# A change to a kernel

A Trainium2 kernel in raw Bass for eight cores. Each change is traced through the code before it is run; then its result is given, and at the end why.

## The inputs

From the reference program:

~~~python
kernel_name = 'mk_perceiver_d1_seqx_r2_5f099f'
~~~

The reference program's inputs, by name, type and shape, before any split over the cores:

~~~text
x: float32 [32, 64, 512]
ctx_512: float32 [32, 512, 256]
L0_xattn_Wq: float32 [512, 512]
L0_xattn_bq: float32 [512]
L0_xattn_Wk: float32 [256, 512]
L0_xattn_bk: float32 [512]
L0_xattn_Wv: float32 [256, 512]
L0_xattn_bv: float32 [512]
L0_attn_Wq: float32 [512, 512]
L0_attn_bq: float32 [512]
L0_attn_gq: float32 [512]
L0_attn_betaq: float32 [512]
L0_attn_Wk: float32 [512, 512]
L0_attn_bk: float32 [512]
L0_attn_gk: float32 [512]
L0_attn_betak: float32 [512]
L0_attn_Wv: float32 [512, 512]
L0_attn_bv: float32 [512]
L0_attn_gv: float32 [512]
L0_attn_betav: float32 [512]
L0_attn_Wfq: float32 [512, 512]
L0_attn_bfq: float32 [512]
L0_attn_Wfk: float32 [512, 512]
L0_attn_bfk: float32 [512]
L0_attn_ga: float32 [512]
L0_attn_ba: float32 [512]
L0_attn_W1: float32 [512, 2048]
L0_attn_b1: float32 [2048]
L0_attn_W2: float32 [2048, 512]
L0_attn_b2: float32 [512]
L0_ffn_gate_w: float32 [512, 8]
L0_ffn_experts: float32 [8, 512, 512]
~~~

## The kernel

This version passes the check below. Parts that the changes do not touch are left out, as marked.

~~~python
import concourse.bass as bass
from concourse import mybir
from contextlib import ExitStack
CORES = 8
B, NQ, D = 32, 64, 512
BC = B // CORES
NK, KD = 512, 256
H, DH = 16, 32
MLP = 2048
E, SLOTS = 8, 8
P = 128
TOK = BC * NQ
T = TOK // P
BPT = P // NQ
DC, CC, KC = D // P, KD // P, NK // P
# ... lines 16 to 21 left out
R = T * E
# ... lines 23 to 37 left out
DENSE = E - GATHERED
U_GATHERED = U_EXP + 2 * DENSE
UNITS = U_EXP + 2 * E
# ... lines 41 to 60 left out
COL_WIDTH = len(COLS) * DC + MLP // P + DC * E
# ... lines 62 to 83 left out
    return SPLIT[:SPLIT.index(u) + 1]
def stage_slot(n):
    return n % STAGES
def in_stage(u):
    return stage_slot(SPLIT.index(u))
def second_half(j):
    return stage_slot(len(SPLIT) + j)
def build(nc, d, out):
    fp32 = mybir.dt.float32
    f32r = mybir.dt.float32r
    bf16 = mybir.dt.bfloat16
    u32 = mybir.dt.uint32
    ALU = mybir.AluOpType
    ACT = mybir.ActivationFunctionType
    AX = mybir.AxisListType.X
    PARTS = ((0, 0), (0, 1), (1, 0))
    ctx = ExitStack()
    with ctx:
        def sb(name, shape, dt=fp32):
            return ctx.enter_context(nc.sbuf_tensor(name, shape, dt))
        def sem(name):
            return ctx.enter_context(nc.semaphore(name))
        cst = sb("cst", [P, CONST_WIDTH])
        c = {n: cst[:, a:b] for n, (a, b) in CONST_COLS.items()}
        rows = sb("rows", [P, len(ROWS), D])
        row = {n: rows[:, i, :] for i, n in enumerate(ROWS)}
        cols = sb("cols", [P, COL_WIDTH])
        col = {n: cols[:, i * DC:(i + 1) * DC] for i, n in enumerate(COLS)}
        b1c = cols[:, len(COLS) * DC:len(COLS) * DC + MLP // P]
        gw = cols[:, len(COLS) * DC + MLP // P:COL_WIDTH].rearrange("p (c e) -> p c e", c=DC)
        res = sb("res", [P, T, D])
        xn = sb("xn", [P, T, D])
        bias_raw = xn[:, :, :].rearrange("p t f -> p (t f)")
        bias = sb("bias", [P, 2 * D], f32r)
        quad_of = sb("quad_of", [P, QUADS, P], f32r)
        idle = sb("idle", [P, 512], bf16)
        probs = sb("probs", [P, T, NK])
        pT = sb("pT", [P, T, KC, P])
        stage = sb("stage", [P, STAGES, UNIT])
        ring = sb("ring", [P, RING, 2, UNIT], f32r)
        xT = sb("xT", [P, 2, DC, TOK], f32r)
        G_SLOTS = 4
        gT = sb("gT", [P, G_SLOTS, 2, 2, TOK], f32r)
        oT = sb("oT", [P, 2, CC, TOK], f32r)
        qT = sb("qT", [P, 2, DC, TOK], f32r)
# ... lines 129 to 135 stand in the diff
        ctxT = area[:, HALF:2 * HALF].rearrange("p (c b k) -> p c b k", c=CC, b=BC)
        W = T * D
        at = [0]
        def place(width):
            at[0] += width
            return area[:, at[0] - width:at[0]]
        qn = place(W).rearrange("p (t f) -> p t f", t=T)
        pqT = qn.rearrange("p t f -> p (t f)").rearrange("p (c q) -> p c q", c=DC)
        kv = place(BC * DC * KVW)
        kn = kv[:, 0:W].rearrange("p (t f) -> p t f", t=T)
        kv = kv.rearrange("p (b c w) -> p b c w", b=BC, c=DC)
        sv = place(T * DC * KVW).rearrange("p (t c w) -> p t c w", t=T, c=DC)
        g32 = place(W).rearrange("p (s f q) -> p s f q", s=2, f=2)
        DENSE_PRODUCTS = DENSE * T
        KEPT = DENSE_PRODUCTS - 4
        kept = area[:, 0:KEPT * D].rearrange("p (n f) -> p n f", n=KEPT)
        held = area[:, KEPT * D:KEPT * D + PARTED * UNIT].rearrange("p (j k f) -> p j k f", j=PARTED, k=2)
        tail_at = KEPT * D + PARTED * UNIT
        wonT = area[:, tail_at:tail_at + 2 * T * P].rearrange("p (g t r) -> p g t r", g=2, t=T)
        routedT = area[:, tail_at + 2 * T * P:tail_at + 2 * T * P + DC * T * ROUTED].rearrange("p (k r) -> p k r", k=DC)
        assert tail_at + 2 * T * P + DC * T * ROUTED <= at[0]
        pk = place(W).rearrange("p (t f) -> p t f", t=T)
        y = pk
        on = place(W).rearrange("p (t f) -> p t f", t=T)
        wcode = on[:, 0, 0:T * P].rearrange("p (t s) -> p t s", t=T)
        wgate = on[:, 1, 0:T * P].rearrange("p (t s) -> p t s", t=T)
        lm = place(TOK)
        picks = lm[:, 0:T * P]
        s0kv = place(BC * DC * HC).rearrange("p (b c h) -> p b c h", b=BC, c=DC)
        aT = sb("aT", [P, CC * TOK])
        o32 = aT[:, :].rearrange("p (t c) -> p t c", t=T)
        aT = aT[:, :].rearrange("p (c q) -> p c q", c=CC)
        minus_half = sb("minus_half", [P, 1])
        amax = sb("amax", [P, T, 1])
        abias = sb("abias", [P, T])
        lsum = sb("lsum", [P, T])
        rl = sb("rl", [P, T])
        pm = sb("pm", [P, T, DC, DH])
        phi0 = sb("phi0", [P, DC])
        zero_key = sb("zero_key", [P, DC, HC])
        lneg = sb("lneg", [P, T, 2])
        lsm = sb("lsm", [P, T, 4])
        s0in = sb("s0in", [P, T, BPT * DC])
        den = sb("den", [P, T, DC, HC])
        gates_pad = sb("gates_pad", [P, DH])
        gates = gates_pad[:, 0:R]
# ... lines 182 to 191 left out
        raw_T = xn.rearrange("p t (c q) -> p t c q", c=DC)
# ... lines 193 to 201 left out
        NORMS = ["x", "x1", "q", "k", "v", "o", "y"]
        bn_all = sb("bn_all", [P, len(NORMS), T, 9])
        bn = {n: bn_all[:, i] for i, n in enumerate(NORMS)}
        mv = {n: sb("mv_" + n, [P, T, 2]) for n in NORMS}
        rstd = {n: sb("rstd_" + n, [P, T]) for n in NORMS}
        banks = ctx.enter_context(nc.psum_tensor("banks", [P, 8, 512], fp32))
        col_inv = banks[:, 1, 2 * R:3 * R]
        row_sum = banks[:, 1, 3 * R:3 * R + T]
        XT_BANKS = {"x": (2, 3), "x1": (2, 3), "o": (6, 4), "y": (6, 7)}
        XT_NTH = {"x": 0, "x1": 1, "o": 2, "y": 3}
        GATE_BANK = 0
        RAW_BANK = 1
# ... lines 214 to 233 left out
        def bank(k):
            return banks[:, k, :]
        def two_banks(k):
            return banks[:, k:k + 2, 0:2 * KVW].rearrange("p a (k w) -> p a k w", k=2)
        def split(ap, n):
            return ap.rearrange("p (a b) -> p a b", a=n)
        def bc(ap, n, shape):
            return ap.unsqueeze(n).broadcast_to(shape)
        def chunks(ap):
            return split(ap, 2)
# ... lines 244 to 265 left out
        rstd_ready = {n: sem("rstd_ready_" + n) for n in NORMS}
# ... lines 267 to 271 left out
        gs_mm, raw_mm, raw_ready, mean_ready = (sem(n) for n in ("gs_mm", "raw_mm", "raw_ready", "mean_ready"))
        xn_added, res_ready = [sem(f"xn_added{t}") for t in range(T)], sem("res_ready")
        xT_mm, xT_hi, xT_lo = sem("xT_mm"), sem("xT_hi"), sem("xT_lo")
# ... lines 275 to 279 left out
        x1_ready, x2_ready = sem("x1_ready"), sem("x2_ready")
# ... lines 281 to 289 left out
        gl_mm, gates_ready = sem("gl_mm"), sem("gates_ready")
# ... lines 291 to 318 left out
        def whole(i, j):
            if i == 0:
                return rows[:, 2 * j:2 * j + 2, :] if j < WHOLE else held[:, j - WHOLE]
            return split(stage[:, second_half(j), :], 2)
# ... lines 323 to 327 left out
        def low(eng, u):
            wait_high(eng, u)
            return eng.tensor_tensor(half(u, 1), stage[:, in_stage(u), :], half(u, 0).bitcast(fp32), ALU.subtract)
        block = ctx.enter_context(nc.Block())
        @block.sync
        def _(sp):
# ... lines 334 to 344 left out
            sp.dma_start(res[:, 0, :], d["x"][0]).then_inc(in_x[0], 16)
            sp.dma_start(res[:, 1, :], d["x"][1]).then_inc(in_x[1], 16)
# ... lines 347 to 353 left out
            for t in range(T):
                part = slice(t * HALF // T, (t + 1) * HALF // T)
                sp.dma_start(area[:, part], d["ctx"][:, part]).then_inc(in_ctx[t], 16)
                if t == 0:
                    sp.dma_start(cst[:, P:LATE], d["consts"][:, P:LATE]).then_inc(in_const, 16)
                    sp.wait_ge(xT_mm, T)
# ... lines 360 to 379 left out
            for n, (t, a, b) in enumerate(SCATTERS):
                part = slice(a * WIDTH, b * WIDTH)
                sp.wait_ge(x3_ready, n + 1)
                sp.dma_start(out[t][:, part], res[:, t, part]).then_inc(out_done, 16)
            sp.wait_ge(out_done, 16 * len(SCATTERS))
        @block.gpsimd
        def _(pool):
            count = [0]
            def edge(ins):
                ins.then_inc(pool_chain, 1)
                count[0] += 1
                return count[0]
            def rsqrt(n, t):
                pool.wait_ge(mv_ready[n], t + 1)
                pool.tensor_tensor(rstd[n][:, t:t + 1], mv[n][:, t, 1:2], minus_half[:, :], ALU.pow)\
                    .then_inc(rstd_ready[n], 1)
# ... lines 396 to 401 left out
            def quads():
                pool.wait_ge(in_const, 16)
                for q in range(QUADS):
                    pool.tensor_scalar(quad_of[:, q, :], c["ones"], c["block_mask"][:, P + q:P + q + 1], None, ALU.mult)\
                        .then_inc(quads_ready, 1)
            def add_norm(t):
                pool.wait_ge(norm_ready["x1"], t + 1)
                pool.tensor_tensor(res[:, t, :], res[:, t, :], xn[:, t, :], ALU.add).then_inc(xn_added[t], 1)
            v = edge(pool.memset(minus_half[:, :], -0.5))
# ... lines 411 to 416 left out
            pool.tensor_tensor(bk_pair[:, :, 1], col["x_bk"], bk_pair[:, :, 0].bitcast(fp32), ALU.subtract).then_inc(vec_pairs, 1)
# ... lines 418 to 425 left out
            def residual(t):
                pool.wait_ge(norm_ready["o"], t + 1)
                pool.wait_ge(xn_added[t], 1)
                pool.tensor_tensor(res[:, t, :], res[:, t, :], on[:, t, :], ALU.add).then_inc(res_ready, 1)
# ... lines 430 to 454 left out
        def _(act):
            done = [0]
            def highs(upto):
                upto = split_upto(min(upto, U_GATHERED - 1))[1:]
                for u in upto[done[0]:]:
# ... lines 460 to 462 left out
                    act.copy(half(u, 0), stage[:, in_stage(u), :]).then_inc(hi_split, 1)
                done[0] = max(done[0], len(upto))
            def high_halves(dst, t, bk, mm, nth, ready):
                act.wait_ge(mm, nth)
                for i in range(2):
                    act.copy(dst[:, 0, 2 * i:2 * i + 2, tile_cols(t)], split(bank(bk), DC)[:, 2 * i:2 * i + 2, :])\
                        .then_inc(ready, 1)
            def norm_high(n, t):
                high_halves(xT, t, XT_BANKS[n][t], xT_mm, XT_NTH[n] * T + t + 1, xT_hi)
# ... lines 472 to 475 left out
            act.copy(bk_pair[:, :, 0], col["x_bk"]).then_inc(vec_high, 1)
# ... lines 477 to 485 left out
            act.copy(aT, banks[:, XK_BANKS, 0:TOK]).then_inc(aT_ready, 1)
# ... lines 487 to 490 left out
            def probs_copy(t):
                act.wait_ge(pT_mm, t + 1)
                act.copy(pT[:, t], split(bank(2 + t), KC)).then_inc(pT_ready, 1)
# ... lines 494 to 497 left out
            def attended_high(t):
                act.wait_ge(oT_mm, t + 1)
                act.copy(oT[:, 0, :, tile_cols(t)], split(bank(2 + t)[:, 0:CC * P], CC)).then_inc(oT_hi, 1)
# ... lines 501 to 539 left out
                    ins = act.activation(halves[:, o, :], halves[:, o, :], ACT.Tanh, bias=col["bfq"][:, f:f + 1])
                ins.then_inc(tanh_q, 1)
                act.wait_ge(tanh_q, u + 1)
                act.activation(pqT[:, 2 * u:2 * u + 2, :], halves, ACT.Identity, bias=1.0).then_inc(pq_ready, 1)
            def second_blocks(t):
                act.wait_ge(kv_mm, t + 1)
                for h in range(HC):
                    act.activation(kv[:, t * BPT + 1, :, h * DH:(h + 1) * DH].rearrange("p (a k) w -> p a k w", a=2),
                                   two_banks(KV_PAIRS[t][1])[:, :, :, h * DH:(h + 1) * DH], ACT.Copy,
                                   scale=c["block_mask"][:, P + h:P + h + 1]).then_inc(kv_block, 1)
            def attended_T(t):
                act.wait_ge(xn_added[t], 1)
                act.wait_ge(xT_mm, XT_NTH["o"] * T + t + 1)
                for i in range(2):
                    act.copy(raw_T[:, t, 2 * i:2 * i + 2], split(bank(XT_BANKS["o"][t]), DC)[:, 2 * i:2 * i + 2]).then_inc(a32_ready, 1)
            queries_high(0)
            highs(12)
            keys_high(0)
            highs(13)
            queries_high(1)
            highs(11)
            probe_exp(0)
            key_features(0)
            keys_high(1)
            highs(U_W1[3])
            query_features(0)
            second_blocks(0)
            probe_exp(1)
            highs(U_W1[3] + 1)
            query_features(1)
            highs(U_W1[3] + 2)
            key_features(1)
            attended_T(0)
            second_blocks(1)
            norm_high("o", 0)
            highs(U_W1[3] + 4)
            attended_T(1)
            norm_high("o", 1)
            highs(STAGES + U_FK + 1)
            for u in range(MLP_UNITS):
                act.wait_ge(unit_mm, finished(U_W1[u]))
                if u >= 2:
                    act.wait_ge(g_ready, u - 1)
                for o in range(2):
                    f = 2 * u + o
                    ins = act.activation(g32[:, u % 2, o, :], bank(H1_BANKS[u % 4])[:, o * TOK:(o + 1) * TOK], ACT.Gelu,
# ... lines 586 to 598 stand in the diff
                wait_expert(act, e, t)
                act.copy(kept[:, n, :], bank(EXPERT_BANKS[n % len(EXPERT_BANKS)])).then_inc(kept_ready, 1)
            for n in range(KEPT):
                keep(n)
            for h, b in enumerate(GATHER_BANKS):
                act.wait_ge(gather_mm, h + 1)
                act.copy(routedT[:, 2 * h:2 * h + 2, :], split(bank(b)[:, 0:2 * T * ROUTED], 2)).then_inc(routedT_ready, 1)
            act.wait_ge(won_mm, 1)
            act.copy(wonT.rearrange("p g t r -> p (g t) r"), split(bank(WON_BANK), 2 * T)).then_inc(wonT_ready, 1)
            for g, b in enumerate(ROUTED_BANKS):
                act.wait_ge(routed_mm, g + 1)
                act.copy(routed[g], bank(b)[:, 0:(D, WIDTH)[g]]).then_inc(routed_ready, 1)
        @block.vector
        def _(dve):
            count = [0]
            def edge(ins):
                ins.then_inc(dve_chain, 1)
                count[0] += 1
                return count[0]
            def after(v):
                dve.wait_ge(dve_chain, v)
            done = [0]
            def lows(upto):
                upto = split_upto(min(upto, U_GATHERED - 1))
                for u in upto[done[0]:]:
                    if u not in POOL_UNITS:
                        low(dve, u).then_inc(lo_dve, 1)
                done[0] = max(done[0], len(upto))
            def stats(n, t, ap):
                after(edge(dve.bn_stats(bn[n][:, t, 0:6], ap)))
                dve.bn_aggr(mv[n][:, t, :], bn[n][:, t, :]).then_inc(mv_ready[n], 1)
            def norm(n, t, out_, in_):
                dve.wait_ge(rstd_ready[n], t + 1)
                dve.tensor_scalar(out_, in_, mv[n][:, t, 0:1], rstd[n][:, t:t + 1], ALU.subtract, ALU.mult)\
                    .then_inc(norm_ready[n], 1)
            def like(vector, ap):
                return split(vector, DC) if len(ap.shape) == 3 else vector
            def centre(n, t, out_, in_, gain):
                dve.wait_ge(in_rows[n], 16)
                dve.wait_ge(mv_ready[n], t + 1)
                return edge(dve.scalar_tensor_tensor(out_, in_, mv[n][:, t, 0:1], like(row[gain], in_), ALU.subtract, ALU.mult))
            def scale(n, t, out_, in_, shift, centred):
                after(centred)
                dve.wait_ge(rstd_ready[n], t + 1)
                dve.scalar_tensor_tensor(out_, in_, rstd[n][:, t:t + 1], like(row[shift], in_), ALU.mult, ALU.add)\
                    .then_inc(norm_ready[n], 1)
            def low_halves(dst, t, bk, hi, nth, ready):
                dve.wait_ge(hi, 2 * nth + 2)
                for i in range(2):
                    dve.tensor_tensor(dst[:, 1, 2 * i:2 * i + 2, tile_cols(t)], split(bank(bk), DC)[:, 2 * i:2 * i + 2, :],
                                      dst[:, 0, 2 * i:2 * i + 2, tile_cols(t)].bitcast(fp32), ALU.subtract)\
                        .then_inc(ready, 1)
            def norm_low(n, t):
                low_halves(xT, t, XT_BANKS[n][t], xT_hi, XT_NTH[n] * T + t, xT_lo)
# ... lines 653 to 655 left out
            after(edge(dve.memset(bn_all[:, :, :, 8:9], D * LN_EPS)))
            for t in range(T):
                dve.wait_ge(in_x[t], 16)
                stats("x", t, res[:, t, :])
            for t in range(T):
                norm("x", t, xn[:, t, :], res[:, t, :])
# ... lines 662 to 666 left out
            for f in range(DC):
                dve.wait_ge(qT_hi, f + 1)
                dve.scalar_tensor_tensor(qT[:, 1, f, :], q_bank(f),
                                         col["x_bq"][:, f:f + 1], qT[:, 0, f, :].bitcast(fp32),
                                         ALU.add, ALU.subtract).then_inc(qT_lo, 1)
            for t in range(T):
# ... lines 673 to 676 left out
                max_done = edge(dve.tensor_reduce(amax[:, t, 0:1], bank(6 + t), AX, ALU.max))
# ... lines 678 to 680 left out
                after(max_done)
                dve.wait_ge(s0_ready, t + 1)
                dve.scalar_tensor_tensor(abias[:, t:t + 1], amax[:, t, 0:1], s0_of[t], s0_of[t],
                                         ALU.add, ALU.subtract, reverse1=True).then_inc(abias_ready, 1)
# ... lines 685 to 688 left out
            dve.tensor_scalar(row_base[:, :], c["block_mask"][:, P + 1:P + 2], float(NQ), None, ALU.mult)
            dve.wait_ge(tanh_0, 1)
            after(edge(dve.tensor_scalar(phi0[:, :], phi0[:, :], 1.0, None, ALU.add)))
            zk_done = edge(dve.tensor_tensor(zero_key[:, :, :], bc(phi0[:, :], 2, [P, DC, HC]),
                                             bc(c["block_mask"][:, P:KVW], 1, [P, DC, HC]), ALU.mult))
            def attended_low(t):
                dve.wait_ge(oT_hi, t + 1)
                dve.tensor_tensor(oT[:, 1, :, tile_cols(t)], split(bank(2 + t)[:, 0:CC * P], CC),
                                  oT[:, 0, :, tile_cols(t)].bitcast(fp32), ALU.subtract).then_inc(oT_lo, 1)
            for i in range(2):
                dve.wait_ge(bias_high, i + 1)
                part = slice(i * D, (i + 1) * D)
                dve.scalar_tensor_tensor(bias[:, part], bias_raw[:, part], c["bias_low"], bias[:, part].bitcast(fp32),
                                         ALU.mult, ALU.add).then_inc(bias_ready, 1)
# ... lines 703 to 709 left out
            dve.tensor_tensor(res[:, 0, :], bank(4), xn[:, 0, :], ALU.add).then_inc(xn_added[0], 1)
            norm_low("x1", 0)
            wait_tile(dve, "x_v", 1)
            dve.tensor_tensor(res[:, 1, :], bank(5), res[:, 1, :], ALU.add).then_inc(x1_ready, 1)
            dve.wait_ge(x1_ready, 1)
            stats("x1", 1, res[:, 1, :])
            norm("x1", 1, xn[:, 1, :], res[:, 1, :])
# ... lines 717 to 727 left out
            def values(t):
                b = split(bank(V_BANKS[t]), DC)
# ... lines 730 to 734 left out
            def probes(t):
                probe = probe_of[t]
                dve.wait_ge(QT_mm, t + 1)
                v = edge(dve.tensor_reduce(probe, bank(QT_BANKS[t]).rearrange("p (c b q) -> p c b q", c=DC, b=BPT),
                                           AX, ALU.add))
                dve.wait_ge(zeroed, 1)
                after(v)
                dve.tensor_tensor(pm[:, t, :, t * BPT * HC:(t + 1) * BPT * HC].rearrange("p c (b h) -> p c b h", b=BPT),
                                  bc(probe, 3, [P, DC, BPT, HC]),
                                  c["probe_mask"].unsqueeze(1).unsqueeze(1).broadcast_to([P, DC, BPT, HC]), ALU.mult)\
                    .then_inc(pm_ready, 1)
            def probe_max(t):
# ... lines 747 to 749 left out
                after(edge(dve.tensor_tensor(lw, lw, c["off_batch"][:, tile_cols(t)], ALU.add)))
                after(edge(dve.tensor_reduce(lneg[:, t, 0:1], lw, AX, ALU.max)))
                dve.tensor_scalar(lneg[:, t, 1:2], lneg[:, t, 0:1], 0.0, -1.0, ALU.max, ALU.mult).then_inc(lm_ready, 1)
            def probe_scores(t):
                lw, s0_exp = logits_of(t)
                dve.wait_ge(exp_ready, t + 1)
                after(edge(dve.tensor_tensor(lsm[:, t, 2:3], lsm[:, t, 0:1], s0_exp, ALU.add)))
                after(edge(dve.reciprocal(lsm[:, t, 3:4], lsm[:, t, 2:3])))
                dve.tensor_scalar(lm[:, tile_cols(t)], lw, lsm[:, t, 3:4], None, ALU.mult)
                mine = slice(t * BPT * DC, (t + 1) * BPT * DC)
                dve.scalar_tensor_tensor(s0in[:, t, :], s0_exp.broadcast_to([P, BPT * DC]), lsm[:, t, 3:4],
                                         c["row_is_bc"][:, mine], ALU.mult, ALU.mult).then_inc(score_ready, 1)
            def weighted_keys(t):
                score, by_batch = scores_of(t)
                dve.wait_ge(ex_mm, t + 1)
                after(zk_done)
                s0_done = edge(dve.tensor_tensor(
                    s0kv[:, t * BPT:(t + 1) * BPT], bc(by_batch.rearrange("p (b c) -> p b c", b=BPT), 3, [P, BPT, DC, HC]),
                    zero_key[:, :, :].unsqueeze(1).broadcast_to([P, BPT, DC, HC]), ALU.mult))
                for i in range(2):
# ... lines 770 to 772 left out
                    dve.scalar_tensor_tensor(by_head, by_head, 1.0, bc(score[:, heads], 2, [P, H // 2, DH]), ALU.add, ALU.mult)\
                        .then_inc(pk_ready, 1)
                return s0_done
            def blocks(t, s0_done):
                dve.wait_ge(kv_mm, t + 1)
                after(s0_done)
                for bt in range(BPT):
# ... lines 780 to 784 left out
                    after(edge(dve.tensor_tensor(sums, sums, s0kv[:, t * BPT + bt].rearrange("p (a k) h -> p a k h", a=2), ALU.add)))
                    dve.tensor_tensor(
                        kv[:, t * BPT + bt, :, first:KVW].rearrange("p (a k) w -> p a k w", a=2), found[:, :, :, first:KVW],
                        c["block_mask"][:, first:KVW].unsqueeze(1).unsqueeze(1).broadcast_to([P, 2, 2, KVW - first]), ALU.mult)\
# ... lines 789 to 791 left out
            def inverses(t):
                dve.wait_ge(nd_mm, t + 1)
                after(edge(dve.tensor_scalar(den[:, t, :, :].rearrange("p (a k) h -> p a k h", a=2),
                                             products(t)[:, :, :, P:KVW], DEN_EPS, None, ALU.add)))
                return edge(dve.reciprocal(den[:, t, :, :], den[:, t, :, :]))
            def attended(t):
                after(inverses(t))
                for a in range(2):
                    v = edge(dve.tensor_tensor(
                        bank(ON_BANKS[t])[:, a * 256:(a + 1) * 256].rearrange("p (k h e) -> p k h e", k=2, h=HC),
                        products(t)[:, a, :, 0:P].rearrange("p k (h e) -> p k h e", h=HC),
                        bc(den[:, t, 2 * a:2 * a + 2, :], 3, [P, 2, HC, DH]), ALU.mult))
                after(v)
# ... lines 805 to 812 left out
            project("k", 0)
            keys(0)
            project("q", 1)
            queries_low(0)
            probes(0)
            queries(1)
            keys_low(0)
            project("k", 1)
            lows(13)
            keys(1)
            probe_max(0)
            queries_low(1)
            project("v", 0)
            probe_scores(0)
            keys_low(1)
            values(0)
            s0_done = weighted_keys(0)
            probes(1)
            project("v", 1)
            values(1)
            probe_max(1)
            blocks(0, s0_done)
            probe_scores(1)
            attended(0)
            centred = attended_centre(0)
            s0_done = weighted_keys(1)
            attended_scale(0, centred)
            blocks(1, s0_done)
            norm_low("o", 0)
            attended(1)
            attended_scale(1, attended_centre(1))
            norm_low("o", 1)
            lows(STAGES + U_FK + 1)
            for u in range(MLP_UNITS):
                dve.wait_ge(g_raw, u + 1)
                if u >= G_SLOTS:
                    dve.wait_ge(unit_mm, U_W2[u - G_SLOTS] + 1)
                after(edge(dve.tensor_copy(gT[:, u % G_SLOTS, 0], g32[:, u % 2])))
                dve.tensor_tensor(gT[:, u % G_SLOTS, 1], g32[:, u % 2], gT[:, u % G_SLOTS, 0].bitcast(fp32), ALU.subtract)\
                    .then_inc(g_ready, 1)
                lows(splittable(U_W1[u] - (u < EARLY)))
            def x2(t):
                wait_tile(dve, "w2", t)
                dve.wait_ge(res_ready, t + 1)
                dve.tensor_tensor(res[:, t, :], bank(2 + t), res[:, t, :], ALU.add).then_inc(x2_ready, 1)
                dve.wait_ge(x2_ready, t + 1)
# ... lines 859 to 886 stand in the diff
                dve.wait_ge(cs_mm, r + 1)
                after(edge(dve.reciprocal(col_inv, bank(1)[:, 0:R])))
                after(edge(dve.tensor_tensor(gates[:, :], gates[:, :], col_inv, ALU.mult)))
                after(edge(dve.tensor_reduce(row_sum, split(gates[:, :], T), AX, ALU.add)))
                after(edge(dve.reciprocal(row_sum, row_sum)))
                dve.tensor_tensor(split(gates[:, :], T), split(gates[:, :], T), bc(row_sum, 2, [P, T, E]), ALU.mult)\
                    .then_inc(sink_done, 1)
                if r == 1:
                    norm_low("y", 1)
            dve.wait_ge(gates_mm, 1)
            by_expert_row = bank(GATE_BANK)[0:RB, 0:NQ]
            after(edge(dve.max(top_v[0:RB], by_expert_row)))
            after(edge(dve.max_index(top_i[0:RB], top_v[0:RB], by_expert_row)))
            after(edge(dve.tensor_scalar(top_f[0:RB], top_i[0:RB], row_base[0:RB], None, ALU.add)))
            dve.tensor_tensor(picks[0:RB].rearrange("p (r b s) -> p r b s", r=R, b=BPT),
                              top_f[0:RB].unsqueeze(1).unsqueeze(1).broadcast_to([RB, R, BPT, SLOTS]),
                              bc(by_row, 3, [RB, R, BPT, SLOTS]), ALU.mult).then_inc(picks_ready, 1)
            dve.wait_ge(picks_mm, 1)
            slots = split(bank(1)[:, 0:T * P], T)
            dve.tensor_scalar(chosen, slots[:, :, DENSE * BS:E * BS], c["token_id"], None, ALU.is_equal).then_inc(chosen_ready, 1)
            after(edge(dve.scalar_tensor_tensor(wcode, slots, c["token_id"], bc(c["slot_code"], 1, [P, T, P]),
                                                ALU.is_equal, ALU.mult)))
            after(edge(dve.tensor_reduce(best[:, 0, :], wcode, AX, ALU.max)))
            after(edge(dve.tensor_scalar(best[:, 1, :], best[:, 0, :], 0.5, None, ALU.max)))
            after(edge(dve.tensor_tensor(wcode, wcode, bc(best[:, 1, :], 2, [P, T, P]), ALU.is_equal)))
            dve.wait_ge(won_zeroed, 1)
            by_slot = split(gates[:, :], T)
            for t in range(T):
                dve.tensor_tensor(won[:, 0, t, :].rearrange("p (e t s) -> p e t s", e=WHOLE, t=T)[:, :, t, :],
                                  split(wcode[:, t, DENSE * BS:(DENSE + WHOLE) * BS], WHOLE),
                                  bc(by_slot[:, t, DENSE:DENSE + WHOLE], 2, [P, WHOLE, BS]), ALU.mult).then_inc(won_ready, 1)
                dve.tensor_tensor(won[:, 1, t, :].rearrange("p (n e t s) -> p n e t s", n=PIECES, e=PARTED, t=T)[:, :, :, t, :],
                                  bc(split(wcode[:, t, (DENSE + WHOLE) * BS:E * BS], PARTED), 1, [P, PIECES, PARTED, BS]),
                                  by_slot[:, t, DENSE + WHOLE:E].unsqueeze(1).unsqueeze(3).broadcast_to([P, PIECES, PARTED, BS]),
                                  ALU.mult).then_inc(won_ready, 1)
            by_expert = [w.rearrange("p t (e s) -> p (t e) s", e=E) for w in (wgate, wcode)]
            after(edge(dve.tensor_tensor(by_expert[0], by_expert[1], bc(gates[:, :], 2, [P, R, BS]), ALU.mult)))
            after(edge(dve.tensor_reduce(gate_of[:, :], by_expert[0], AX, ALU.add)))
            last = {}
            for i, n in enumerate(ADD_ORDER):
                e, t = EXPERT_ORDER[n]
                if n < KEPT:
                    dve.wait_ge(kept_ready, n + 1)
                    product = kept[:, n, :]
                else:
                    wait_expert(dve, e, t)
# ... lines 933 to 935 left out
                dve.scalar_tensor_tensor(res[:, t, :], product, gate_of[:, t * E + e:t * E + e + 1], res[:, t, :],
                                         ALU.mult, ALU.add).then_inc(added, 1)
                last[t] = i + 1
            for n, (t, a, b) in enumerate(SCATTERS):
                part = split(res[:, t, a * WIDTH:b * WIDTH], b - a)
# ... lines 941 to 944 left out
        def _(pe):
# ... lines 946 to 949 left out
            def transposes(bk, in_, n):
                for k in range(n):
                    ins = pe.transpose(bank(bk)[:, k * P:(k + 1) * P], in_(k), ident)
                return ins
# ... lines 954 to 999 left out
                    if i == 0:
                        between()
                if t == 0:
                    ins.then_inc(tile0_mm, 1)
            def norm_transposes(n, t, bk, src, mm):
                pe.wait_ge(norm_ready[n], t + 1)
                transposes(bk, lambda k: src[:, t, k * P:(k + 1) * P], DC).then_inc(mm, 1)
            def x_transposes(n, t, src):
                norm_transposes(n, t, XT_BANKS[n][t], src, xT_mm)
            def half_ready(n, t, i, l=1):
                pe.wait_ge(xT_lo if l == 1 else xT_hi, 2 * (XT_NTH[n] * T + t) + i + 1)
            def both_ready(n):
                def ready(l, k):
                    if k % 2 == 0:
                        half_ready(n, T - 1, k // 2, l)
                return ready
            pe.wait_ge(idle_ready, 1)
            def load_up(n, bk=7):
                for _ in range(n):
                    pe.matmul(bank(bk), res[:, 0, 0:P], res[:, 0, :], start=True, stop=True)
            keep_clock(8)
            pe.wait_ge(in_x[0], 16)
            load_up(1)
            pe.wait_ge(in_ident, 16)
            pe.matmul(bank(4), ident, res[:, 0, :], start=True, stop=False)
            for t in range(T):
                x_transposes("x", t, xn)
            load_up(1)
            for u in range(2):
                stationary(U_XQ + u, [q_bank(2 * u + o) for o in range(2)], xT, both_ready("x") if u == 0 else lambda l, k: None,
                           BY_PART if u == 0 else BY_OUTPUT)
            def by_key_bias(t):
                for k in range(DC):
                    for l in range(2):
                        ins = pe.matmul(bank(S0_BANKS[t])[:, 0:2], qT[:, l, k, tile_cols(t)], bk_pair[:, k, :],
                                        start=(k == 0 and l == 0), stop=(k == DC - 1 and l == 1))
                ins.then_inc(s0_mm, 1)
            stationary(U_XK, [banks[:, XK_BANKS][:, o, 0:TOK] for o in range(2)], qT, lambda l, k: pe.wait_ge((qT_hi, qT_lo)[l], k + 1), BY_INPUT)
            pe.wait_ge(vec_pairs, 1)
            by_key_bias(0)
            pe.wait_ge(in_ctxT, 16)
            pe.wait_ge(aT_ready, 1)
            for t in range(T):
                for k in range(CC):
                    for bt in range(BPT):
                        b = t * BPT + bt
# ... lines 1046 to 1052 stand in the diff
            def probs_context(t, chunks=range(KC)):
                pe.wait_ge(in_ctx[t], 16)
                pe.wait_ge(pT_ready, t + 1)
                for k in chunks:
                    for bt in range(BPT):
                        ins = pe.matmul(bank(t)[bt * NQ:(bt + 1) * NQ, 0:KD], pT[:, t, k, bt * NQ:(bt + 1) * NQ],
                                        ctxs[:, t * BPT + bt, k, :], start=(k == 0), stop=(k == KC - 1))
                if k == KC - 1:
                    ins.then_inc(pv_mm, 1)
            def attended_transposes(t):
                pe.wait_ge(o_ready, t + 1)
                transposes(2 + t, lambda k: o32[:, t, k * P:(k + 1) * P], CC).then_inc(oT_mm, 1)
            def attended_values(t):
                moving(U_XV, bank(4 + t), lambda l, k: oT[:, l, k, tile_cols(t)],
# ... lines 1067 to 1072 stand in the diff
            attended_transposes(0)
            add_bias(bank(5), "x_bv")
            probs_context(1, range(KC // 2))
            attended_values(0)
            probs_context(1, range(KC // 2, KC))
            add_bias(bank(Q_BANKS[0]), "bq")
            attended_transposes(1)
            add_bias(bank(K_BANKS[0]), "bk")
            add_bias(bank(V_BANKS[0]), "bv")
            x_transposes("x1", 0, xn)
            attended_values(1)
            pe.wait_ge(xn_added[0], 1)
            add_bias(bank(Q_BANKS[1]), "bq")
            def query_transposes(t):
                norm_transposes("q", t, QT_BANKS[t], qn, QT_mm)
            def key_transposes(t):
                norm_transposes("k", t, KT_BANKS[t], kn, KT_mm)
            def probe_logits(t):
                pe.wait_ge(pm_ready, t + 1)
                pe.wait_ge(KT_lo, 2 * (t + 1))
                lw, _ = logits_of(t)
                for l in range(2):
                    for k in range(DC):
                        ins = pe.matmul(lw[k * DH:(k + 1) * DH, :], pm[:, t, k, :], kT[:, l, k, tile_cols(t)].bitcast(fp32),
                                        start=(l == 0), stop=(l == 1))
                ins.then_inc(lg_mm, 1)
            def token_scores(t):
                pe.wait_ge(score_ready, t + 1)
                score, by_batch = scores_of(t)
                pe.matmul(score, lm[:, tile_cols(t)], c["head_of_row"], start=True, stop=True)
                pe.matmul(by_batch, c["row_to_feature"], s0in[:, t, :], start=True, stop=True).then_inc(ex_mm, 1)
            def key_features(t, within=lambda k: None):
                if t == 1:
                    pe.wait_ge(pq_ready, 1)
                projection(U_FK, t, FK_BANKS, kT, "bfk", ready=lambda l, i: pe.wait_ge((KT_hi, KT_lo)[l], 2 * t + i + 1),
                           within=within)
            def query_features(u):
                if u == 1:
                    pe.wait_ge(KT_lo, 2 * T)
                stationary(U_FQ + u, chunks_of(FQ_BANKS[u]), qT, lambda l, k: pe.wait_ge((QT_hi, QT_lo)[l], 2 + k // 2 + 1))
            def keys_by_values(t):
                pe.wait_ge(ones_set, 1)
                pe.wait_ge(norm_ready["v"], t + 1)
                if t == 1:
                    pe.wait_ge(pq_ready, 2)
                for k in range(DC):
# ... lines 1119 to 1136 left out
            def early_up(u, t):
                wait_unit(pe, U_W1[u])
                for o in range(2):
                    for k in range(DC):
# ... lines 1141 to 1143 left out
                        ins = pe.matmul(bank(H1_BANKS[u])[:, o * TOK + t * P:o * TOK + (t + 1) * P],
                                        native(U_W1[u])[:, at:at + P], raw_T[:, t, k, :],
# ... lines 1146 to 1150 left out
            projection(U_K, 0, K_BANKS, xT, between=lambda: x_transposes("x1", 1, xn))
            projection(U_Q, 1, Q_BANKS, xT, ready=lambda l, i: half_ready("x1", 1, i, l))
            query_transposes(0)
            projection(U_K, 1, K_BANKS, xT, "bk")
            key_transposes(0)
            projection(U_V, 0, V_BANKS, xT)
            query_transposes(1)
            probe_logits(0)
            key_features(0)
            key_transposes(1)
            projection(U_V, 1, V_BANKS, xT)
            token_scores(0)
            query_features(0)
            keys_by_values(0)
            probe_logits(1)
            query_features(1)
            by_queries(0, 0)
            token_scores(1)
            key_features(1, within=lambda k: by_queries(0, 1) if k == 1 else None)
            keep_clock(4, 6)
            keys_by_values(1)
            x_transposes("o", 0, on)
            early_up(0, 0)
            for u in range(2):
                by_queries(1, u)
            for u in range(1, EARLY):
                early_up(u, 0)
            pe.wait_ge(mv_ready["o"], T)
            add_bias(bank(2), "b2")
            x_transposes("o", 1, on)
            add_bias(bank(3), "b2")
            for u in range(EARLY):
                early_up(u, 1)
            def down(u, t, between=lambda k: None):
                last = u == MLP_UNITS - 1
                ins = moving(U_W2[u], bank(2 + t), lambda l, k: gT[:, u % G_SLOTS, l, k, tile_cols(t)], last=last, between=between)
                if t == T - 1:
                    ins.then_inc(unit_mm, 1)
                elif last:
                    ins.then_inc(tile0_mm, 1)
            for what, u in MLP_ORDER[EARLY:-SKEW]:
                if what == "w1":
                    if u >= 4:
                        pe.wait_ge(g_raw, u - 3)
                    stationary(U_W1[u], chunks_of(H1_BANKS[u % 4]), xT,
                               lambda l, k: half_ready("o", T - 1, k // 2, l) if k % 2 == 0 else None)
                else:
# ... lines 1198 to 1206 stand in the diff
                    ins = pe.matmul(bank(GATE_BANK)[:, t * E:(t + 1) * E], raw_T[:, t, k, :], gw[:, k, :],
                                    start=(k == 0), stop=(k == DC - 1))
                ins.then_inc(gl_mm, 1)
            for u in range(MLP_UNITS - SKEW, MLP_UNITS):
                pe.wait_ge(g_ready, u + 1)
                down(u, 0)
# ... lines 1213 to 1230 stand in the diff
                    x_transposes("y", 1, y)
                if rest == 0 and 0 <= r < SINKHORN_ROUNDS:
                    if r == 0:
                        pe.wait_ge(gates_ready, 1)
                    else:
                        pe.wait_ge(sink_done, r)
                    pe.matmul(bank(1)[:, 0:R], c["same_batch"], gates[:, :], start=True, stop=True).then_inc(cs_mm, 1)
                if n == LAST_ROUND + 6:
                    pe.wait_ge(sink_done, SINKHORN_ROUNDS)
                    for b in range(BPT):
                        ins = pe.matmul(bank(GATE_BANK)[b * DH:(b + 1) * DH, 0:NQ], gates_pad[:, :], ident[:, b * NQ:(b + 1) * NQ],
                                        start=True, stop=True)
                    ins.then_inc(gates_mm, 1)
                if n == LAST_ROUND + 14:
                    pe.wait_ge(picks_ready, 1)
                    pe.matmul(bank(1)[:, 0:T * P], c["ones"][0:RB, :], picks[0:RB, :], start=True, stop=True).then_inc(picks_mm, 1)
            def dense(n, i):
                e, t = EXPERT_ORDER[n]
                if i == 0 and n >= len(EXPERT_BANKS):
                    pe.wait_ge(kept_ready, n - len(EXPERT_BANKS) + 1)
                ins = moving(U_EXP + 2 * e + i, bank(EXPERT_BANKS[n % len(EXPERT_BANKS)]),
                             lambda l, k: xT[:, l, 2 * i + k, tile_cols(t)],
                             first=(i == 0), last=(i == 1), between=lambda k: routing(12 * n + 6 * i + k),
                             ready=lambda l: half_ready("y", t, i, l))
                if t == T - 1:
                    ins.then_inc(unit_mm, 1)
                elif i == 1:
                    ins.then_inc(tile0_mm, 1)
            for n in range(DENSE_PRODUCTS):
                for i in range(2):
                    dense(n, i)
            pe.wait_ge(chosen_ready, 1)
            for h, b in enumerate(GATHER_BANKS):
                by_slots = bank(b)[:, 0:2 * T * ROUTED].rearrange("p (k e t s) -> p k e t s", k=2, e=GATHERED, t=T)
                for t in range(T):
                    for k in range(2):
                        at = (2 * h + k) * P
                        ins = pe.matmul(by_slots[:, k, :, t, :], y[:, t, at:at + P], split(chosen[:, t, :], GATHERED),
                                        start=True, stop=True)
                ins.then_inc(gather_mm, 1)
            S = T * BS
            def slots_of(j, k):
                return routedT[:, k, j * S:(j + 1) * S]
            for i in range(2):
                pe.wait_ge(routedT_ready, i + 1)
# ... lines 1276 to 1309 left out
def constants():
# ... lines 1311 to 1328 left out
    put("slot_code", (p % SLOTS * E + p // BS + 1)[None, :])
# ... lines 1330 to 1333 left out
def kernel(**inputs):
# ... lines 1335 to 1348 left out
    experts = [moving(a["L0_ffn_experts"][e]) for e in range(E)]
    units += [half for e in range(DENSE) for half in experts[e]]
    units += [experts[e][i] for i in range(2) for e in range(DENSE, E)]
# ... lines 1352 to 1356 left out
    gate = a["L0_ffn_gate_w"].reshape(DC, P, E).transpose(1, 0, 2).reshape(P, DC * E)
# ... lines 1358 to 1365 left out
    for core in range(CORES):
# ... lines 1367 to 1379 left out
~~~

## The check

Each version is built for the chip and then run in the instruction-level simulator with its race detector on. The run must end, and the outputs must be finite and agree with the reference within bounds. A version can fail by a data race, a semaphore race, a deadlock, NaN or inf, wrong values, a read of memory that it has not written, or a refusal by the build. The simulator fills memory that was never written with NaN and refuses most reads of bytes that still belong to an earlier tile.

## Change 1, to the kernel above

~~~diff
--- before.py
+++ after.py
@@ -129,7 +129,7 @@
         kT = sb("kT", [P, 2, DC, TOK], f32r)
         bk_pair = sb("bk_pair", [P, DC, 2], f32r)
         gate_sum = sb("gate_sum", [P, E])
-        mean_part = sb("mean_part", [P, T, E])
+        mean_part = sb("mean_part", [P, E])
         area = sb("area", [P, 2 * BC * NK * CC])
         HALF = BC * NK * CC
         ctxs = area[:, 0:HALF].rearrange("p (b k c) -> p b k c", b=BC, k=KC)
@@ -586,13 +586,12 @@
                                          bias=b1c[:, f:f + 1])
                 ins.then_inc(g_raw, 1)
                 highs(splittable(U_W1[u] - (u < EARLY)))
-            def raw_copy(t):
-                act.wait_ge(raw_mm, t + 1)
-                act.copy(raw_T[:, t], split(bank(RAW_BANK), DC)).then_inc(raw_ready, 1)
-            raw_copy(0)
             highs(U_GATHERED - 1)
+            act.wait_ge(xT_mm, XT_NTH["y"] * T + 1)
+            act.copy(raw_T[:, 0], split(bank(XT_BANKS["y"][0]), DC)).then_inc(raw_ready, 1)
             norm_high("y", 0)
-            raw_copy(1)
+            act.wait_ge(raw_mm, 1)
+            act.copy(raw_T[:, 1], split(bank(RAW_BANK), DC)).then_inc(raw_ready, 1)
             norm_high("y", 1)
             def keep(n):
                 e, t = EXPERT_ORDER[n]
@@ -859,28 +858,26 @@
                 stats("y", t, res[:, t, :])
             def y_norm(t):
                 norm("y", t, y[:, t, :], res[:, t, :])
-            def gate_mean(t):
-                dve.wait_ge(rstd_ready["y"], t + 1)
-                dve.tensor_scalar(mean_part[:, t, :], gate_sum[:, :], mv["y"][:, t, 0:1], rstd["y"][:, t:t + 1], ALU.mult, ALU.mult)\
+            def gate_values():
+                dve.wait_ge(rstd_ready["y"], T)
+                dve.tensor_scalar(mean_part[:, :], gate_sum[:, :], mv["y"][:, 1, 0:1], rstd["y"][:, 1:2], ALU.mult, ALU.mult)\
                     .then_inc(mean_ready, 1)
-            def gate_values(t):
-                dve.wait_ge(mean_ready, t + 1)
-                dve.wait_ge(gl_mm, t + 1)
-                return edge(dve.scalar_tensor_tensor(gates[:, t * E:(t + 1) * E], bank(GATE_BANK)[:, t * E:(t + 1) * E],
-                                                     rstd["y"][:, t:t + 1], mean_part[:, t, :], ALU.mult, ALU.subtract))
+                dve.wait_ge(gl_mm, 1)
+                dve.tensor_copy(gates[:, 0:E], bank(GATE_BANK)[:, 0:E])
+                dve.wait_ge(mean_ready, 1)
+                dve.wait_ge(gl_mm, T)
+                return edge(dve.scalar_tensor_tensor(gates[:, E:T * E], bank(GATE_BANK)[:, E:T * E],
+                                                     rstd["y"][:, 1:2], mean_part[:, :], ALU.mult, ALU.subtract))
             dve.wait_ge(gs_mm, 1)
             after(edge(dve.tensor_reduce(gate_sum[:, :], bank(GATE_BANK)[:, T * E:(T + DC) * E].rearrange("p (c e) -> p e c", c=DC),
                                          AX, ALU.add)))
             x2(0)
             y_norm(0)
-            gate_mean(0)
             lows(U_GATHERED - 2)
-            gate_values(0)
             lows(U_GATHERED - 1)
             norm_low("y", 0)
             x2(1)
-            gate_mean(1)
-            after(gate_values(1))
+            after(gate_values())
             dve.tensor_scalar(gates[:, :], gates[:, :], GATE_MIN, None, ALU.max).then_inc(gates_ready, 1)
             y_norm(1)
             for r in range(SINKHORN_ROUNDS):
@@ -1046,7 +1043,6 @@
                         ins = pe.matmul(bank(6 + t)[bt * NQ:(bt + 1) * NQ, :], aT[:, k, b * NQ:(b + 1) * NQ], ctxT[:, k, b, :],
                                         start=(k == 0), stop=(k == CC - 1))
                 ins.then_inc(sc_mm, 1)
-            by_key_bias(1)
             def probs_transposes(t):
                 pe.wait_ge(probs_ready, t + 1)
                 transposes(2 + t, lambda k: probs[:, t, k * P:(k + 1) * P], KC).then_inc(pT_mm, 1)
@@ -1067,6 +1063,7 @@
                        ready=lambda l: pe.wait_ge((oT_hi, oT_lo)[l], t + 1))\
                     .then_inc(unit_mm if t == T - 1 else tile0_mm, 1)
             probs_transposes(0)
+            by_key_bias(1)
             probs_context(0)
             probs_transposes(1)
             add_bias(bank(4), "x_bv", first=False)
@@ -1198,9 +1195,9 @@
                     pe.wait_ge(g_ready, u + 1)
                     for t in range(T):
                         down(u, t)
-            def raw_transposes(t):
-                pe.wait_ge(x2_ready, t + 1)
-                transposes(RAW_BANK, lambda k: res[:, t, k * P:(k + 1) * P], DC).then_inc(raw_mm, 1)
+            def raw_transposes():
+                pe.wait_ge(x2_ready, T)
+                transposes(RAW_BANK, lambda k: res[:, 1, k * P:(k + 1) * P], DC).then_inc(raw_mm, 1)
             def gate_logits(t):
                 pe.wait_ge(raw_ready, t + 1)
                 for k in range(DC):
@@ -1213,18 +1210,17 @@
             pe.matmul(bank(GATE_BANK)[:, T * E:(T + DC) * E], c["ones"], gw.rearrange("p c e -> p (c e)"), start=True, stop=True)\
                 .then_inc(gs_mm, 1)
             for n, u in enumerate(range(MLP_UNITS - SKEW, MLP_UNITS)):
-                if n == 1:
-                    raw_transposes(0)
                 if n == 2:
-                    gate_logits(0)
                     x_transposes("y", 0, y)
                 down(u, 1)
             FIRST_ROUND, PER_ROUND = 11, 6
             LAST_ROUND = FIRST_ROUND + PER_ROUND * (SINKHORN_ROUNDS - 1)
             def routing(n):
                 r, rest = divmod(n - FIRST_ROUND, PER_ROUND)
+                if n == 3:
+                    gate_logits(0)
                 if n == 5:
-                    raw_transposes(1)
+                    raw_transposes()
                 if n == 8:
                     gate_logits(1)
                 if n == FIRST_ROUND + 3:
~~~

### Trace

**Step 1. The hunks.**
- `mean_part` shrinks from `[P, T, E]` to `[P, E]`.
- ACT: `raw_copy` is gone. Tile 0 of `raw_T` now comes from bank `XT_BANKS["y"][0]` = 6 after `xT_mm`. Tile 1 comes from bank 1 after `raw_mm` ≥ 1.
- DVE: `gate_mean(t)` and `gate_values(t)` become a single `gate_values()` after `x2(1)`. It touches `mean_ready`, `gl_mm`, `gates` and bank 0.
- PE: `by_key_bias(1)` moves behind `probs_transposes(0)` (`S0_BANKS[1]`, `s0_mm`).
- PE: `raw_transposes` serves tile 1 only, on bank 1 with `raw_mm`.
- PE: `gate_logits(0)` moves to `routing(3)` (bank 0, `gl_mm`), `raw_transposes()` stays at 5 and `gate_logits(1)` at 8.

**Step 2. `mean_part`.** The only writer is `dve.tensor_scalar(mean_part[:, :], ...)`, `[P, 8]`, incrementing `mean_ready` to 1. The reader is the `scalar_tensor_tensor` after `dve.wait_ge(mean_ready, 1)`. Shapes agree: `gates[:, E:T*E]` is `[P, 8]` with T = 2. The scalars `mv["y"][:, 1, 0:1]` and `rstd["y"][:, 1:2]` are covered by `rstd_ready["y"]` ≥ 2, which Pool raises only after `mv_ready` ≥ 2. Sound.

**Step 3. Does tile 0 get the right value?** Previously the logit was rstd·(x·W) minus rstd·mean·sum(W). Now `y_norm(0)` writes (x − mean)·rstd into `y[:, 0]`. PE transposes that into bank 6, ACT copies it to `raw_T[:, 0]`, and `gate_logits(0)` multiplies it by `gw`. The product is already the logit, so a plain `tensor_copy` suffices. Tile 1 keeps the old formula, with raw `res[:, 1]` transposed. Algebra is equal.

**Step 4. ACT tile 0.** `act.wait_ge(xT_mm, XT_NTH["y"] * T + 1)` is ≥ 7. The earlier x, x1 and o transposes give 6, so 7 is y tile 0. `raw_ready` goes to 1 at that copy and 2 at the tile 1 copy, while `gate_logits(t)` waits t + 1. The ACT copy of bank 6 and the two copies of `norm_high("y", 0)` share one FIFO queue. DVE's `norm_low("y", 0)` waits on `xT_hi`, raised after them, so bank 6 has no ACT/DVE overlap. Old readers of `raw_T` are the `early_up` matmuls; PE finishes matmuls in order and `xT_mm` = 7 comes later. Closed.

**Step 5. Can the PE stop at `routing(3)`?** It falls in dense(0, 0), calls 0..5. `gate_logits(0)` needs `raw_ready` 1, which needs `highs(U_GATHERED - 1)` and `xT_mm` 7, already issued at n == 2 of the down loop. The same `highs` stood ahead of `norm_high("y", 0)`, which the tile 0 dense product needs through `half_ready`. `routing(5)` waits `x2_ready` 2. DVE's `x2(1)` needs `wait_tile(dve, "w2", 1)`, from downs issued before, and `norm_low("y", 0)`, fed by ACT. `routing(8)` waits `raw_ready` 2, from ACT after `raw_mm` 1. DVE then waits `gl_mm` 1 and 2. No printed wait closes a cycle.

**Step 6. Bank 0 before `gate_logits(0)`.** DVE reads columns 16:48 for `gate_sum`, then waits on that reduction. Then `y_norm(0)` leads to `norm_ready`, PE transpose, ACT copy, `raw_ready` 1 and `gate_logits(0)`. That is a complete chain, so this read precedes the write.

**Step 7. Bank 0 before `gate_logits(1)`.** New DVE order:
`x2(1)` raises `x2_ready` to 2, then `stats("y", 1)`, then the wait `rstd_ready["y"]` 2, then the `mean_part` write, then `gl_mm` ≥ 1, then `dve.tensor_copy(gates[:, 0:E], bank(GATE_BANK)[:, 0:E])`.
PE and ACT order:
`x2_ready` 2, then raw transposes to bank 1, then `raw_mm` 1, then the ACT copy, then `raw_ready` 2, then `gate_logits(1)`, which writes `bank(GATE_BANK)[:, 8:16]`.
Both branches fork at `x2_ready` = 2. Does anything make the PE wait for the `tensor_copy`? The copy increments nothing. The next DVE increment after it is the `dve_chain` edge, which itself sits behind `gl_mm` ≥ 2, and so behind the PE writes. `mean_ready` is raised earlier, and its shown wait is DVE's. The printed PE waits between calls 3 and 8 are `raw_ready`, `x2_ready` and tile 0 halves; ACT waits only for `raw_mm`. None depends on the copy.

The old text had `gate_values(0)` before `x2(1)`. Its bank 0 read therefore preceded `x2_ready` 2 on the DVE FIFO, and hence `gate_logits(1)`. That order is lost.

**Step 8. Is different-column access harmless?** The Trainium skill's PSUM page says a TensorE write and a VectorE read in the same bank and quadrant collide even on disjoint columns. Both accesses span all 128 partitions of bank 0, so all four quadrants are shared. The two branches are also close in length: bn_stats over 512, aggregation, a Pool pow and a small DVE op, against four transposes, one ACT copy of 512 and the PE call stream. Overlap is realistic, not only formal. The bytes are disjoint, and `start=True` clears bits, not data, so values would survive in a model without the bank rule; a detector that watches banks sees an unordered pair.

**Step 9. The `gates` read-after-write.** `tensor_copy` writes `gates[:, 0:8]` without an increment, and the clamp reads it after `after(gate_values())`. That waits for completion of the later instruction on the strict FIFO DVE queue, so the copy is finished. No fault there.

**Step 10. Bank 1.** `raw_transposes` writes bank 1 once. The later `same_batch` matmul waits `gates_ready`, which follows `gl_mm` 2 and the ACT read. Removing the tile 0 transposes removes one use and adds none.

**Step 11. `by_key_bias(1)`.** PE now waits `probs_ready` 1 first. The DVE loop handles t = 0 before t = 1, and `abias_ready` 1 needs only `s0_ready` 1. The producer of `s0_ready`, the exp lines and `S0_BANKS` are left out, so a cycle or a shared bank cannot be judged. The printed order shows no need of tile 1 for tile 0.

**Step 12. Weighing.** The firm finding is step 7: the DVE read of bank 0 and the PE writes of `gate_logits(1)` to bank 0 have no order between them. Values and waits otherwise hold, so the forecast is a reported PSUM bank conflict. The remaining doubt is whether the detector flags disjoint columns when the simulated times do not meet.

Verdict before the run: it fails with a data race (chance of passing: 21 in 100).

### Result

The version failed with a data race.

~~~text
PsumBankConflict: PSUM bank conflict (core 0): PE WRITE(banks) and the earlier DVE READ(banks) both use PSUM bank 0, partitions 0-31, and nothing orders them: the earlier instruction is DVE instruction #173 and engine PE is only synchronized with DVE instructions through #169.
Prior Instruction I-855 : DVE TensorCopy wait:S[gl_mm]>=1 out=[dt.float32@gates_pad_set:[[32, 128], [1, 8]]] in=[dt.float32@banks_set:[[4096, 128], [1, 8]]] 
Current Instruction I-1963 :  PE Matmult wait:S[raw_ready]>=2 out=[dt.float32@banks_set+8:[[4096, 128], [1, 8]]] in=[dt.float32@cols_set+32:[[64, 128], [1, 8]], dt.float32@xn_set+512:[[1024, 128], [1, 128]]] start_tensor_calc=True stop_tensor_calc=False tile_size=(128, 128) tile_position=(0, 0) 
~~~

## Trying a fix

Step 7 found this. I-855, DVE instruction #173, is its unincremented `tensor_copy`; I-1963 is the bank 0 write of `gate_logits(1)`; PE's synchronization through #169 falls short of the copy. Moving the copy behind `gl_mm` ≥ T supplies the missing order.

~~~diff
--- before.py
+++ after.py
@@ -863,8 +863,7 @@
                 dve.tensor_scalar(mean_part[:, :], gate_sum[:, :], mv["y"][:, 1, 0:1], rstd["y"][:, 1:2], ALU.mult, ALU.mult)\
                     .then_inc(mean_ready, 1)
-                dve.wait_ge(gl_mm, 1)
-                dve.tensor_copy(gates[:, 0:E], bank(GATE_BANK)[:, 0:E])
                 dve.wait_ge(mean_ready, 1)
                 dve.wait_ge(gl_mm, T)
+                dve.tensor_copy(gates[:, 0:E], bank(GATE_BANK)[:, 0:E])
                 return edge(dve.scalar_tensor_tensor(gates[:, E:T * E], bank(GATE_BANK)[:, E:T * E],
                                                      rstd["y"][:, 1:2], mean_part[:, :], ALU.mult, ALU.subtract))
~~~

Both DVE reads now follow both logit groups, and the next PE write of bank 0 waits for `sink_done`. The `start=True` of `gate_logits(1)` clears bits, not the data in columns 0:8, so tile 0 survives. PE never waits for the copy, so no cycle appears. The later `dve_chain` count covers the copy before the clamp. The remaining risk is a fault beyond I-1963 or a value mismatch in the selection; both look unlikely. Chance of passing: 88 in 100.

The patched version passed the check.

The run confirms that the new order satisfies the detector and that the tile 0 logits survive in bank 0; it was not run on a chip. The patch cures the fault and gives up only the copy's overlap with `gate_logits(1)`. Ahead of `x2(1)` is another place. The forecast's "PE never waits for the copy" is false: the clamp that raises `gates_ready` comes behind the copy, and `pe.wait_ge(gates_ready, 1)` waits for it. PE reaches that wait only after it has issued `gate_logits(1)`, so there is still no cycle. "The next PE write of bank 0" assumes that the left-out `EXPERT_BANKS` omits bank 0.

## Why change 1 failed

The deciding rule comes from the Trainium skill's PSUM page: two engines must not be in one bank and quadrant at once, even on disjoint columns. The original kernel was protected by `gate_values(0)` ahead of `x2(1)`: on DVE's FIFO queue its bank 0 read came before the add that raises `x2_ready` to 2. The result on a chip could be harmed: if the accesses overlap, the page gives PSUM_COLLISION, status 1004, and wrong data read. That overlap was not run on a chip.

The trace in hindsight. The forecast of a bank conflict was right. Step 7 decided it, and step 8 supplied the rule about disjoint columns.

Recounted: the `xT_mm` wait is 3·2 + 1 = 7, and the tile 1 logits are columns 8:16.

The result settles the doubt left in step 12: the detector reports an unordered pair on disjoint columns. Step 11 left open the hidden producer of `s0_ready` and the hidden `S0_BANKS`. The patched version leaves the moved `by_key_bias(1)` alone and passes, so that move is sound in the simulator. Step 5 rested partly on `EXPERT_ORDER` and `moving`, which are left out; the failing run reached `gate_logits(1)`, so PE did not stop before it.

To carry over. When a PSUM read is moved past the instruction whose increment releases another engine's write to the same bank and quadrant, check that some later wait of that engine still covers the read ahead of that write or, where the columns are disjoint, that the read waits for that write; disjoint columns alone are not enough.
